# A change to a kernel

A Trainium2 kernel in Tile for eight cores. Each change is traced through the code before it is run; then its result is given, and at the end why.

## The inputs

From the reference program:

~~~python
kernel_name = 'mk_metaformer_d1_conv_nchw384_0df0a3'
~~~

The reference program's inputs, by name, type and shape, before any split over the cores:

~~~text
x: bfloat16 [8, 384, 32, 32]
L0_conv_qkv_w: bfloat16 [384, 1152]
L0_conv_qkv_b: bfloat16 [1152]
L0_conv_proj_w: bfloat16 [384, 384]
L0_conv_proj_b: bfloat16 [384]
L0_conv_mlp_w1: bfloat16 [2, 192]
L0_conv_mlp_b1: bfloat16 [192]
L0_conv_mlp_w2: bfloat16 [192, 8]
L0_conv_mlp_b2: bfloat16 [8]
L0_ffn_W1: bfloat16 [1536, 384]
L0_ffn_b1: bfloat16 [1536]
L0_ffn_W2: bfloat16 [384, 1536]
L0_ffn_b2: bfloat16 [384]
~~~

## The kernel

This version passes the check below.

~~~python
from contextlib import ExitStack
import ml_dtypes
import numpy as np
import concourse.bass as bass
from concourse import mybir
from concourse.libnrt import PhysicalAddress, get_dma_mask_from_physical, logical_to_physical_core_id
F = mybir.dt.float32
B = mybir.dt.bfloat16
ACT = mybir.ActivationFunctionType
ALU = mybir.AluOpType
AX = mybir.AxisListType
ET = mybir.EngineType
LIM = 127.99999
SC = 48.0 ** -0.5
def input_shard_spec():
    return {"x": (("core_a", "core_b", "hbm"), None, None, None)}
def fl(ap):
    return ap.rearrange("p a b -> p (a b)")
def _consts():
    u, cc = np.meshgrid(31.0 - np.arange(63), 31.0 - np.arange(64), indexing="ij")
    rel = np.stack([u.reshape(-1), cc.reshape(-1), np.full(4032, 31.0)]).astype(ml_dtypes.bfloat16)
    return rel
def kernel(tc, ins, outs):
    nc = tc.nc
    x = ins["x"]
    qkv_w, qkv_b = ins["L0_conv_qkv_w"], ins["L0_conv_qkv_b"]
    proj_w, proj_b = ins["L0_conv_proj_w"], ins["L0_conv_proj_b"]
    mw1, mb1, mw2 = ins["L0_conv_mlp_w1"], ins["L0_conv_mlp_b1"], ins["L0_conv_mlp_w2"]
    W1, b1, W2, b2 = ins["L0_ffn_W1"], ins["L0_ffn_b1"], ins["L0_ffn_W2"], ins["L0_ffn_b2"]
    egrid = nc.dram_tensor("egrid", [8, 4032], B)
    pidm = nc.inline_tensor(np.array([[1.0]] * 5 + [[0.0]] * 3, dtype=np.float32), "ffnmask")
    reld = nc.inline_tensor(_consts(), "reltab")
    idd = nc.inline_tensor(np.eye(128, dtype=np.float32), "ident")
    idbd = nc.inline_tensor(np.eye(128).astype(ml_dtypes.bfloat16), "identb")
    pid = nc.sync.partition_id()
    with tc.sbuf_pool(name="c", bufs=1) as c, tc.sbuf_pool(name="w", bufs=2) as w, \
            tc.psum_pool(name="s", bufs=3) as psS, tc.psum_pool(name="pv", bufs=1) as psV, \
            tc.psum_pool(name="mi", bufs=1) as psM, ExitStack() as st:
        early = st.enter_context(ExitStack())
        ep = early.enter_context(tc.sbuf_pool(name="early", bufs=1))
        ms = st.enter_context(tc.manual_schedule(
            engines={ET.PE, ET.Activation, ET.DVE, ET.Pool, ET.SP}))
        rel = ep.tile([3, 4032], B, name="rel")
        nc.scalar.dma_start(out=rel[:], in_=reld[:, :])
        w1s = c.tile([3, 192], B, name="w1s")
        nc.scalar.dma_start(out=w1s[0:2], in_=mw1[:, :])
        nc.scalar.dma_start(out=w1s[2:3], in_=mb1[:].unsqueeze(0))
        nc.scalar.preload_act_table_set("gelu_and_others")
        xt = c.tile([128, 3, 1024], B, name="xt")
        xv = x[0].rearrange("(k p) h w -> p k (h w)", p=128)
        for n in range(2):
            nc.sync.dma_start(out=xt[:, :, n * 512:(n + 1) * 512], in_=xv[:, :, n * 512:(n + 1) * 512])
        idb = c.tile([128, 128], B, name="idb")
        nc.sync.dma_start(out=idb[:], in_=idbd[:, :])
        w2b = c.tile([128, 3, 8], B, name="w2b")
        nc.vector.memset(w2b[:], 0.0)
        wraw = c.tile([128, 3, 1152], B, name="wraw")
        nc.sync.dma_start(out=wraw[:], in_=qkv_w[:, :].rearrange("(k p) n -> p k n", p=128))
        nc.sync.dma_start(out=w2b[:, 0], in_=mw2[0:128, :])
        nc.sync.dma_start(out=w2b[0:64, 1], in_=mw2[128:192, :])
        nc.sync.dma_start(out=w2b[64:128, 2], in_=mw2[128:192, :])
        bqb = c.tile([128, 8], B, name="bqb")
        nc.vector.memset(bqb[:], 0.0)
        for hh in range(2):
            nc.sync.dma_start(
                out=bqb[hh * 64:hh * 64 + 48, 0:4],
                in_=qkv_b[0:384].rearrange("(j e d) -> e d j", e=2, d=48)[hh])
        idf = c.tile([128, 128], F, name="idf")
        nc.sync.dma_start(out=idf[:], in_=idd[:, :])
        w1t = c.tile([128, 3, 1536], B, name="w1t")
        nc.sync.dma_start_transpose(out=w1t[:], in_=W1[:, :])
        w2t = c.tile([128, 12, 384], B, name="w2t")
        nc.sync.dma_start_transpose(out=w2t[:], in_=W2[:, :])
        for hh in range(2):
            nc.sync.dma_start(
                out=bqb[hh * 64:hh * 64 + 48, 4:8],
                in_=qkv_b[768:1152].rearrange("(j e d) -> e d j", e=2, d=48)[hh])
        small = c.tile([128, 18], B, name="small")
        nc.sync.dma_start(out=small[:, 0:3], in_=proj_b[:].rearrange("(k p) -> p k", p=128))
        nc.sync.dma_start(out=small[:, 3:6], in_=b2[:].rearrange("(k p) -> p k", p=128))
        nc.sync.dma_start(out=small[:, 6:18], in_=b1[:].rearrange("(k p) -> p k", p=128))
        msk = c.tile([128, 1], F, name="msk")
        nc.sync.dma_start(out=msk[:], in_=pidm[bass.ds(pid, 1), :].broadcast_to([128, 1]))
        ones = c.tile([128, 128], B, name="ones")
        nc.vector.memset(ones[:], 1.0)
        onesf = c.tile([1, 128], F, name="onesf")
        nc.vector.memset(onesf[:], 1.0)
        mhalf = c.tile([128, 4], F, name="mhalf")
        nc.vector.memset(mhalf[:], -0.5)
        w2f = c.tile([128, 3, 32], F, name="w2f")
        nc.vector.memset(w2f[:], 0.0)
        qT = [c.tile([128, 1024], B, name=f"qT{j}") for j in range(4)]
        kT = [c.tile([128, 1024], B, name=f"kT{j}") for j in range(4)]
        vs = [c.tile([128, 8, 2, 64], B, name=f"vs{j}") for j in range(4)]
        wqk = [c.tile([128, 3, 2, 2, 64], B, name=f"wqk{j}") for j in range(4)]
        for j in range(4):
            nc.vector.memset(wqk[j][:, :, :, :, 48:64], 0.0)
            nc.vector.memset(vs[j][:, :, :, 48:64], 1.0)
        wp = c.tile([128, 4, 384], B, name="wp")
        nc.gpsimd.memset(wp[:], 0.0)
        xn = c.tile([128, 3, 1024], B, name="xn", tag="xn")
        hidA = ep.tile([128, 4, 1008], F, name="hidA")
        hidB = ep.tile([128, 2, 1008], F, name="hidB")
        def relmm(i):
            ps = psS.tile([128, 2, 512], F, name="ps", tag="s")
            for m in range(2):
                if i < 4:
                    nc.tensor.matmul(ps[:, m, 0:504], lhsT=w1s[:, 0:128],
                                     rhs=rel[:, i * 1008 + m * 504:i * 1008 + m * 504 + 504], start=True, stop=True)
                else:
                    for e in range(2):
                        o = (2 * e + i - 4) * 1008 + m * 504
                        nc.tensor.matmul(ps[64 * e:64 * e + 64, m, 0:504], lhsT=w1s[:, 128:192],
                                         rhs=rel[:, o:o + 504], start=True, stop=True, skip_group_check=True)
            dst = hidA[:, i] if i < 4 else hidB[:, i - 4]
            nc.scalar.activation(dst.rearrange("p (m f) -> p m f", m=2), ps[:, :, 0:504], ACT.Gelu, scale=1.0 / 31.0)
        gp = []
        def gridmm(kc):
            if not gp:
                gp.append(psV.tile([128, 512], F, name="gp0", tag="pv"))
                gp.append(psM.tile([128, 512], F, name="gp1", tag="mi"))
            for m in range(2):
                for q in range(4):
                    hid = hidA[:, q] if kc == 0 else hidB[:, q % 2]
                    nc.tensor.matmul(gp[m][32 * q:32 * q + 32, 0:504], lhsT=w2f[:, 0 if kc == 0 else 1 + q // 2],
                                     rhs=hid[:, m * 504:m * 504 + 504],
                                     start=(kc == 0), stop=(kc == 1), skip_group_check=True)
        def ln_sq(src, n):
            sq = w.tile([128, 3, 512], B, name="sq", tag="sq")
            sl = slice(n * 512, (n + 1) * 512)
            nc.vector.tensor_tensor(sq[:], src[:, :, sl], src[:, :, sl], op=ALU.mult)
            return sq
        def ln_sum(src, n, sq, pool, tag):
            ps = pool.tile([128, 512], F, name="lns", tag=tag)
            for i in range(4):
                for k in range(3):
                    o = n * 512 + i * 128
                    nc.tensor.matmul(ps[:, i:i + 1], lhsT=src[:, k, o:o + 128], rhs=ones[:, 0:1],
                                     start=(k == 0), stop=(k == 2), skip_group_check=True)
            for i in range(4):
                for k in range(3):
                    nc.tensor.matmul(ps[:, 4 + i:5 + i], lhsT=sq[:, k, i * 128:(i + 1) * 128], rhs=ones[:, 0:1],
                                     start=(k == 0), stop=(k == 2), skip_group_check=True)
            return ps
        def ln_small(ps, eps):
            s8 = w.tile([128, 8], F, name="s8", tag="s8")
            nc.vector.tensor_scalar(s8[:], ps[:, 0:8], 1.0 / 384.0, None, op0=ALU.mult)
            hl = w.tile([128, 12], B, name="hl", tag="hl")
            nc.vector.tensor_copy(hl[:, 0:4], s8[:, 0:4])
            nc.vector.tensor_tensor(hl[:, 4:8], s8[:, 0:4], hl[:, 0:4], op=ALU.subtract)
            m2 = w.tile([128, 4], F, name="m2", tag="m2")
            nc.vector.tensor_tensor(m2[:], s8[:, 0:4], s8[:, 0:4], op=ALU.mult)
            var = w.tile([128, 4], F, name="var", tag="var")
            nc.vector.tensor_tensor(var[:], s8[:, 4:8], m2[:], op=ALU.subtract)
            nc.vector.tensor_scalar(var[:], var[:], 0.0, eps, op0=ALU.max, op1=ALU.add)
            nc.gpsimd.tensor_tensor(hl[:, 8:12], var[:], mhalf[:], op=ALU.pow)
            return hl
        def bcol(ap):
            return ap.broadcast_to([128, 128])
        def ln_bm(hl, mb):
            for i in range(4):
                o = mb[:, i * 128:(i + 1) * 128]
                nc.tensor.matmul(o, lhsT=bcol(hl[:, i:i + 1]), rhs=idb[:], start=True, stop=False, skip_group_check=True)
                nc.tensor.matmul(o, lhsT=bcol(hl[:, 4 + i:5 + i]), rhs=idb[:], start=False, stop=True, skip_group_check=True)
        def ln_br(hl, rb):
            for i in range(4):
                nc.tensor.matmul(rb[:, i * 128:(i + 1) * 128], lhsT=bcol(hl[:, 8 + i:9 + i]), rhs=idb[:],
                                 start=True, stop=True, skip_group_check=True)
        def ln_d(src, n, mb):
            d = w.tile([128, 3, 512], B, name="d", tag="d")
            nc.vector.tensor_tensor(d[:], src[:, :, n * 512:(n + 1) * 512], mb.unsqueeze(1).broadcast_to([128, 3, 512]),
                                    op=ALU.subtract)
            return d
        def ln_r(rb, act):
            rs = w.tile([128, 512], B, name="rs", tag="rs")
            if act:
                nc.scalar.activation(rs[:], rb, ACT.Copy)
            else:
                nc.vector.tensor_copy(rs[:], rb)
            return rs
        def ln_m(dst, n, d, rs):
            nc.vector.tensor_tensor(dst[:, :, n * 512:(n + 1) * 512], d[:], rs[:].unsqueeze(1).broadcast_to([128, 3, 512]),
                                    op=ALU.mult)
        def wpad(j):
            for t in range(2):
                nc.gpsimd.tensor_copy(wqk[j][:, :, t, :, 0:48],
                                      wraw[:, :, t * 384 + j * 96:t * 384 + j * 96 + 96].rearrange("p k (e d) -> p k e d", e=2))
        def rev(n):
            hi = 1023 - n * 512
            lo = hi - 512
            return slice(hi, lo if lo >= 0 else None, -1)
        def qk_mm(j, t, n, ps):
            for k in range(3):
                nc.tensor.matmul(ps, lhsT=fl(wqk[j][:, k, t]), rhs=xn[:, k, n * 512:(n + 1) * 512],
                                 start=(k == 0), stop=(k == 2))
        warm = c.tile([128, 512], B, name="warm")
        nc.vector.memset(warm[:], 1.0)
        wps = psM.tile([128, 512], F, name="wps", tag="mi")
        for i in range(6):
            nc.tensor.matmul(wps[:], lhsT=ones[:], rhs=warm[:], start=True, stop=True)
        bqf = c.tile([128, 4], F, name="bqf")
        relmm(0)
        relmm(1)
        relmm(2)
        sq0 = ln_sq(xt, 0)
        st0 = ln_sum(xt, 0, sq0, psM, "mi")
        sq1 = ln_sq(xt, 1)
        hl0 = ln_small(st0, 1e-6)
        relmm(3)
        st1 = ln_sum(xt, 1, sq1, psV, "pv")
        relmm(4)
        relmm(5)
        mb0 = psS.tile([128, 2, 512], F, name="mb0", tag="s")
        ln_bm(hl0, mb0[:, 0])
        d0 = ln_d(xt, 0, mb0[:, 0])
        ln_br(hl0, mb0[:, 1])
        rs0 = ln_r(mb0[:, 1], False)
        ln_m(xn, 0, d0, rs0)
        wpad(0)
        hl1 = ln_small(st1, 1e-6)
        nc.vector.tensor_copy(bqf[:], bqb[:, 0:4])
        nc.scalar.preload_act_table_set("natural_log_exp_and_others")
        kq0 = psS.tile([128, 2, 512], F, name="kq0", tag="s")
        qk_mm(0, 1, 0, kq0[:, 0])
        nc.scalar.activation(kT[0][:, 0:512], kq0[:, 0], ACT.Copy)
        qk_mm(0, 0, 0, kq0[:, 1])
        nc.scalar.activation(qT[0][:, rev(0)], kq0[:, 1], ACT.Identity, bias=bqf[:, 0:1])
        nc.vector.tensor_copy(w2f[:, :, 0:8], w2b[:])
        mb1 = psS.tile([128, 2, 512], F, name="mb1", tag="s")
        ln_bm(hl1, mb1[:, 0])
        d1 = ln_d(xt, 1, mb1[:, 0])
        ln_br(hl1, mb1[:, 1])
        rs1 = ln_r(mb1[:, 1], False)
        ln_m(xn, 1, d1, rs1)
        gridmm(0)
        gridmm(1)
        for j in range(1, 4):
            wpad(j)
        smf = c.tile([128, 18], F, name="smf")
        pbf, b2f, b1f = smf[:, 0:3], smf[:, 3:6], smf[:, 6:18]
        for hh in range(2):
            nc.sync.dma_start(
                out=wp[hh * 64:hh * 64 + 48],
                in_=proj_w[:, :].rearrange("(j e d) n -> e d j n", e=2, d=48)[hh])
        gm = c.tile([128, 2], F, name="gm")
        for m in range(2):
            nc.vector.tensor_reduce(gm[:, m:m + 1], gp[m][:, 0:504], AX.X, ALU.max)
        nc.vector.tensor_tensor(gm[:, 0:1], gm[:, 0:1], gm[:, 1:2], op=ALU.max)
        early.close()
        att = st.enter_context(ExitStack())
        ptp = att.enter_context(tc.sbuf_pool(name="pt", bufs=20, reuse_waits="tile"))
        ea = att.enter_context(tc.sbuf_pool(name="ea", bufs=1, reuse_waits="tile"))
        E = [ea.tile([128, 2, 60, 32], B, name=f"E{j}") for j in range(4)]
        gr = c.tile([1, 32], F, name="gr")
        gr4 = c.tile([1, 4, 32], F, name="gr4")
        nbias = c.tile([128, 1], F, name="nbias")
        eg = c.tile([128, 2, 504], B, name="eg")
        def gmax():
            tp = psS.tile([128, 2, 512], F, name="tp", tag="s")
            nc.tensor.transpose(tp[0:1, 0, 0:128], gm[:, 0:1], idf[:])
            nc.vector.tensor_reduce(gr[:], tp[0:1, 0, 0:128].rearrange("p (q h) -> p h q", q=4), AX.X, ALU.max)
            nc.vector.tensor_copy(gr4[:], gr[:].unsqueeze(1).broadcast_to([1, 4, 32]))
            nc.tensor.matmul(tp[:, 1, 0:1], lhsT=fl(gr4[:]), rhs=onesf[0:1, 0:1], start=True, stop=True)
            nc.vector.tensor_scalar(nbias[:], tp[:, 1, 0:1], -1.0, 66.0, op0=ALU.mult, op1=ALU.add)
        def egrid_exp():
            for m in range(2):
                nc.scalar.activation(eg[:, m], gp[m][:, 0:504], ACT.Exp, bias=nbias[:, 0:1])
            for q in range(4):
                nc.sync.dma_start(out=egrid[:, q * 1008:(q + 1) * 1008], in_=fl(eg[32 * q:32 * q + 8]))
            for h in range(8):
                for a in range(4):
                    nc.sync.dma_start(out=E[h // 2][32 * a:32 * a + 32, h % 2],
                                      in_=bass.AP(tensor=egrid, offset=h * 4032 + a * 64, ap=[[1, 32], [64, 60], [1, 32]]))
        def kq1():
            ps = psS.tile([128, 2, 512], F, name="kq1", tag="s")
            qk_mm(0, 1, 1, ps[:, 0])
            nc.vector.tensor_copy(kT[0][:, 512:1024], ps[:, 0])
            qk_mm(0, 0, 1, ps[:, 1])
            nc.vector.tensor_scalar(qT[0][:, rev(1)], ps[:, 1], bqf[:, 0:1], None, op0=ALU.add)
        def q_proj(j, n):
            ps = psM.tile([128, 512], F, name="psq", tag="mi")
            qk_mm(j, 0, n, ps[:])
            nc.vector.tensor_scalar(qT[j][:, rev(n)], ps[:], bqf[:, j:j + 1], None, op0=ALU.add)
        def k_proj(j, n):
            ps = psM.tile([128, 512], F, name="psk", tag="mi")
            qk_mm(j, 1, n, ps[:])
            nc.vector.tensor_copy(kT[j][:, n * 512:(n + 1) * 512], ps[:])
        def v_proj(j, n):
            ps = psM.tile([128, 512], F, name="psv", tag="mi")
            for i in range(4):
                kt = 4 * n + i
                for k in range(3):
                    nc.tensor.matmul(ps[:, i * 96:(i + 1) * 96], lhsT=xn[:, k, kt * 128:(kt + 1) * 128],
                                     rhs=wraw[:, k, 768 + j * 96:864 + j * 96], start=(k == 0), stop=(k == 2),
                                     skip_group_check=True)
            nc.vector.tensor_copy(vs[j][:, 4 * n:4 * n + 4, :, 0:48],
                                  ps[:, 0:384].rearrange("p (t e d) -> p t e d", t=4, e=2))
        oT = [c.tile([128, 1024], B, name=f"oT{j}") for j in range(4)]
        ous = {}
        def norm_a(j, n, pv):
            ou = w.tile([128, 512], B, name="ou", tag="ou")
            nc.vector.tensor_copy(ou[:], pv[:])
            ous[j, n] = ou
        def norm_b(j, n):
            ou = ous[j, n]
            lp = psM.tile([128, 512], F, name="lp", tag="mi")
            for q in range(4):
                nc.tensor.matmul(lp[:, 2 * q:2 * q + 2], lhsT=ou[:, q * 128:(q + 1) * 128], rhs=sel[:],
                                 start=True, stop=True, skip_group_check=True)
            lr = w.tile([128, 8], F, name="lr", tag="lr")
            nc.vector.reciprocal(lr[:], lp[:, 0:8])
            lb = w.tile([128, 8], B, name="lb", tag="lb")
            nc.vector.tensor_copy(lb[:], lr[:])
            ous[j, n] = (ou, lb)
        def norm_c(j, n):
            ou, lb = ous.pop((j, n))
            rb = psM.tile([128, 512], F, name="rb", tag="mi")
            for q in range(4):
                for hh in range(2):
                    nc.tensor.matmul(rb[64 * hh:64 * hh + 64, q * 128:(q + 1) * 128],
                                     lhsT=lb[:, 2 * q + hh:2 * q + hh + 1].broadcast_to([128, 64]), rhs=idb[:],
                                     start=True, stop=True, skip_group_check=True)
            nc.vector.tensor_tensor(oT[j][:, rev(1 - n)], rb[:], ou[:], op=ALU.mult)
        nm1 = c.tile([128, 5], F, name="nm1")
        nm2 = c.tile([128, 5], F, name="nm2")
        def bin_mean1(g):
            ps = psM.tile([128, 512], F, name="psb", tag="mi")
            for k in range(3):
                nc.tensor.matmul(ps[:, 0:307], lhsT=ones[:], rhs=w1t[:, k, g * 307:(g + 1) * 307], start=(k == 0), stop=(k == 2))
            nc.vector.tensor_reduce(nm1[:, g:g + 1], ps[:, 0:307], AX.X, ALU.add)
        def bin_mean2():
            ps = psM.tile([128, 512], F, name="psb", tag="mi")
            for k in range(12):
                nc.tensor.matmul(ps[:, 0:380], lhsT=ones[:], rhs=w2t[:, k, 0:380], start=(k == 0), stop=(k == 11))
            nc.vector.tensor_reduce(nm2[:, 0:5], ps[:, 0:380].rearrange("p (g f) -> p g f", g=5), AX.X, ALU.add)
        def bin_scale(nm, cnt):
            nc.vector.tensor_scalar(nm[:], nm[:], 1.0 / cnt, None, op0=ALU.mult)
        def bin_apply(wt, g, gs, nm):
            v = wt[:, :, g * gs:(g + 1) * gs]
            nc.vector.tensor_scalar(v, v, nm[:, g:g + 1], 1e30, op0=ALU.subtract, op1=ALU.mult)
            nc.vector.tensor_scalar(v, v, 1.0, -1.0, op0=ALU.min, op1=ALU.max)
        def vbias():
            ps = psM.tile([128, 512], F, name="psvb", tag="mi")
            for m in range(3):
                for j in range(4):
                    nc.tensor.matmul(ps[:, m:m + 1], lhsT=wp[:, j, m * 128:(m + 1) * 128], rhs=bqb[:, 4 + j:5 + j],
                                     start=(j == 0), stop=(j == 3), skip_group_check=True)
            nc.vector.tensor_copy(smf[:], small[:])
            nc.vector.tensor_tensor(pbf, pbf, ps[:, 0:3], op=ALU.add)
        t = c.tile([128, 3, 1024], B, name="t")
        tn = c.tile([128, 3, 1024], B, name="tn", tag="xn")
        def proj(n, m):
            ps = psM.tile([128, 512], F, name="psp", tag="mi")
            sl = slice(n * 512, (n + 1) * 512)
            for j in range(4):
                nc.tensor.matmul(ps[:], lhsT=wp[:, j, m * 128:(m + 1) * 128], rhs=oT[j][:, sl],
                                 start=(j == 0), stop=(j == 3))
            nc.vector.scalar_tensor_tensor(t[:, m, sl], in0=ps[:], scalar=pbf[:, m:m + 1], in1=xt[:, m, sl],
                                           op0=ALU.add, op1=ALU.add)
        l2 = {}
        def ln2_a(n):
            sq = ln_sq(t, n)
            st_ = ln_sum(t, n, sq, psM, "mi")
            l2[n] = ln_small(st_, 1e-5)
        def ln2_b(n):
            mb = psM.tile([128, 512], F, name="mb2", tag="mi")
            ln_bm(l2[n], mb[:])
            d = ln_d(t, n, mb[:])
            rb = psV.tile([128, 512], F, name="rb2", tag="pv")
            ln_br(l2[n], rb[:])
            rs = ln_r(rb[:], True)
            ln_m(tn, n, d, rs)
        units = [(j, n, kt) for j in range(4) for n in range(2) for kt in range(8)]
        N = len(units)
        C = N // 2
        fill = {}
        def at(step, f, *a):
            fill.setdefault(step, []).append((f, a))
        at(0, kq1)
        at(0, egrid_exp)
        at(1, v_proj, 0, 0)
        at(2, v_proj, 0, 1)
        for j in range(1, 4):
            b0 = 8 * (j - 1)
            for i, (f, n) in enumerate(((q_proj, 0), (k_proj, 0), (k_proj, 1), (v_proj, 0), (v_proj, 1), (q_proj, 1))):
                at(b0 + (2 if j == 1 else 1) + i, f, j, n)
        for g in range(5):
            at(4 + g, bin_mean1, g)
        at(9, bin_scale, nm1, 307.0 * 384.0)
        at(9, bin_mean2)
        at(10, bin_scale, nm2, 76.0 * 1536.0)
        at(11, vbias)
        for g in range(5):
            at(12 + 2 * g, bin_apply, w1t, g, 307, nm1)
            at(13 + 2 * g, bin_apply, w2t, g, 76, nm2)
        stile, ptile, pvt = {}, {}, {}
        def qk(i):
            j, n, kt = units[i]
            s = psS.tile([128, 2, 512], F, name="s", tag="s")
            qo = 512 * (1 - n)
            for hh in range(2):
                r = slice(64 * hh, 64 * hh + 64)
                nc.tensor.matmul(s[:, hh], lhsT=kT[j][r, kt * 128:(kt + 1) * 128], rhs=qT[j][r, qo:qo + 512],
                                 start=True, stop=True)
            stile[i] = s
        def soft(i):
            p = ptp.tile([128, 2, 512], B, name="p")
            nc.scalar.activation(p[:], stile.pop(i)[:], ACT.Exp, scale=SC)
            ptile[i] = p
        def mult(i):
            j, n, kt = units[i]
            p = ptile[i]
            ro = 4 * kt + 16 * (1 - n)
            ew = E[j][:, :, ro:ro + 16].rearrange("p e a b -> p e (a b)")
            (nc.gpsimd if i % 4 == 1 else nc.vector).tensor_tensor(p[:], p[:], ew, op=ALU.mult)
        def pvm(i):
            j, n, kt = units[i]
            if kt == 0:
                pvt[j, n] = psV.tile([128, 512], F, name="pv", tag="pv")
            pv = pvt[j, n]
            p = ptile.pop(i)
            for hh in range(2):
                nc.tensor.matmul(pv[64 * hh:64 * hh + 64, :], lhsT=vs[j][:, kt, hh], rhs=p[:, hh],
                                 start=(kt == 0), stop=(kt == 7), skip_group_check=True)
        LAG0 = 6
        qk(0)
        qk(1)
        gmax()
        nc.vector.memset(w1t[:, :, 1535:1536], 0.0)
        nc.vector.memset(w2t[:, :, 380:384], 0.0)
        sel = c.tile([128, 2], B, name="sel")
        nc.vector.tensor_copy(sel[:, 0:1], idf[:, 48:49])
        nc.vector.tensor_copy(sel[:, 1:2], idf[:, 112:113])
        emitted = 0
        cy = 0
        while cy < C or emitted < N or fill:
            if cy < C:
                soft(2 * cy)
                soft(2 * cy + 1)
            fs = fill.pop(cy, [])
            if cy == 0:
                for f, a in fs:
                    f(*a)
                fs = []
            if cy + 1 < C:
                qk(2 * cy + 2)
                qk(2 * cy + 3)
            if cy % 2 == 1 and cy >= LAG0 - 1 and emitted < N:
                nb = 2 if emitted + 8 <= 2 * cy - 2 else 1
                if cy >= C:
                    nb = 1
                for _ in range(nb):
                    for i in range(emitted, emitted + 4):
                        pvm(i)
                    emitted += 4
                    j, n, kt = units[emitted - 1]
                    if kt == 7:
                        norm_a(j, n, pvt.pop((j, n)))
                        at(cy + 1, norm_b, j, n)
                        at(cy + 2, norm_c, j, n)
                        if j == 3:
                            for m in range(3):
                                at(cy + 3, proj, n, m)
                            at(cy + 4, ln2_a, n)
                            at(cy + 5, ln2_b, n)
            for f, a in fs:
                f(*a)
            if cy < C:
                mult(2 * cy)
                mult(2 * cy + 1)
            cy += 1
        att.close()
        lt = st.enter_context(tc.sbuf_pool(name="late", bufs=1, reuse_waits="tile"))
        def gscale(mx, mult, tag):
            mx1 = c.tile([128, 1], F, name="mx1" + tag)
            nc.vector.tensor_reduce(mx1[:], mx[:], AX.X, ALU.max)
            tp = psM.tile([128, 512], F, name="tpg", tag="mi")
            nc.tensor.transpose(tp[0:1, 0:128], mx1[:], idf[:])
            g = c.tile([1, 4], F, name="g" + tag)
            nc.vector.tensor_reduce(g[:, 0:1], tp[0:1, 0:128], AX.X, ALU.max)
            nc.vector.tensor_scalar(g[:, 1:2], g[:, 0:1], 1e-5, 1.0 / 128.0, op0=ALU.add, op1=ALU.mult)
            nc.vector.reciprocal(g[:, 2:3], g[:, 1:2])
            gb = psM.tile([128, 512], F, name="gb", tag="mi")
            nc.tensor.matmul(gb[:, 0:1], lhsT=onesf[0:1, :], rhs=g[:, 2:3], start=True, stop=True)
            s = c.tile([128, 1], F, name="s" + tag)
            if mult is None:
                nc.vector.tensor_copy(s[:], gb[:, 0:1])
            else:
                nc.vector.tensor_tensor(s[:], gb[:, 0:1], mult[:], op=ALU.mult)
            return s
        y = lt.tile([128, 12, 1024], B, name="y")
        mx = c.tile([128, 24], F, name="mx")
        for n in range(2):
            sl = slice(n * 512, (n + 1) * 512)
            for m in range(12):
                pool, tag = ((psS, "s"), (psS, "s"), (psS, "s"), (psV, "pv"), (psM, "mi"))[m % 5]
                ps = pool.tile([128, 512], F, name="psf", tag=tag)
                for k in range(3):
                    nc.tensor.matmul(ps[:], lhsT=w1t[:, k, m * 128:(m + 1) * 128], rhs=tn[:, k, sl],
                                     start=(k == 0), stop=(k == 2))
                nc.scalar.activation(y[:, m, sl], ps[:], ACT.Identity, bias=b1f[:, m:m + 1])
                nc.vector.tensor_reduce(mx[:, 12 * n + m:12 * n + m + 1], y[:, m, sl], AX.X, ALU.max, apply_absolute_value=True)
        s1 = gscale(mx, None, "1")
        acc = [psS.tile([128, 2, 512], F, name=f"acc{o}", tag="s") for o in range(3)]
        def accs(o, n):
            return acc[o][:, n]
        for m in range(12):
            nc.scalar.activation(y[:, m], y[:, m], ACT.Gelu, scale=s1[:, 0:1])
            nc.vector.tensor_scalar(y[:, m], y[:, m], LIM, None, op0=ALU.min)
            for o in range(3):
                for n in range(2):
                    nc.tensor.matmul(accs(o, n), lhsT=w2t[:, m, o * 128:(o + 1) * 128], rhs=y[:, m, n * 512:(n + 1) * 512],
                                     start=(m == 0), stop=(m == 11))
        z = lt.tile([128, 3, 1024], F, name="z")
        mz = c.tile([128, 6], F, name="mz")
        for o in range(3):
            for n in range(2):
                sl = slice(n * 512, (n + 1) * 512)
                nc.scalar.activation(z[:, o, sl], accs(o, n), ACT.Identity, bias=b2f[:, o:o + 1])
                nc.vector.tensor_reduce(mz[:, 2 * o + n:2 * o + n + 1], z[:, o, sl], AX.X, ALU.max, apply_absolute_value=True)
        s2 = gscale(mz, msk, "2")
        ob = [c.tile([128, 1024], B, name=f"ob{o}") for o in range(3)]
        for o in range(3):
            nc.vector.tensor_scalar(z[:, o], z[:, o], s2[:, 0:1], LIM, op0=ALU.mult, op1=ALU.min)
            nc.vector.scalar_tensor_tensor(ob[o][:], in0=z[:, o], scalar=-LIM, in1=t[:, o], op0=ALU.max, op1=ALU.add)
        ev = [lt.tile([128, 8, 1024], B, name=f"ev{o}") for o in range(3)]
        with tc.collective(replica_groups=[list(range(8))], shared_outs=[e[:] for e in ev], sems=3) as cc:
            for arm in tc.SwitchCoreId([ET.Pool], n=512):
                r = arm.logical % 8
                dst = logical_to_physical_core_id(arm.logical - r, arm.node_id_4, trn_type="TRN2")
                pa = PhysicalAddress.from_phys(dst)
                mask = get_dma_mask_from_physical(arm.pa.phys, dst)
                total = 0
                for q in range(8):
                    pq = logical_to_physical_core_id(arm.logical - r + q, arm.node_id_4, trn_type="TRN2")
                    total += bin(get_dma_mask_from_physical(pq, dst)).count("1")
                for o in range(3):
                    cc.remote_dma(ev[o][:, r], ob[o][:], remote_sem=cc.sems[o], pid=pa.pnc, routing_id=pa.rid,
                                  dma_engine_mask=mask)
                if r == 0:
                    for o in range(3):
                        cc.wait_inc(cc.sems[o], total, acquire=[ev[o][:]])
        for k in tc.Switch({ET.SP: pid}, 8):
            if k == 0:
                for o in range(3):
                    for r in range(0, 8, 4):
                        nc.sync.dma_start(out=outs[0][r:r + 4, o * 128:(o + 1) * 128].rearrange("r p h w -> p r (h w)"),
                                          in_=ev[o][:, r:r + 4])
~~~

## The check

Each version is built for the chip and then run in the instruction-level simulator with its race detector on. The run must end, and the outputs must be finite and agree with the reference within bounds. A version can fail by a data race, a semaphore race, a deadlock, NaN or inf, wrong values, a read of memory that it has not written, or a refusal by the build. The simulator fills memory that was never written with NaN and refuses most reads of bytes that still belong to an earlier tile. Tile gives a tile its slot at its first write; tiles of one tag take their slots in the order in which the code first writes them, while other ready work may be reordered; a deadlock over slots is found when the kernel is built. The race detector takes semaphore waits and drains, with what follows from them, as order. Queue order serves between TensorE's matmuls and transposes, except in the row-tile case below; on another engine it does not order a compute instruction's write after an earlier compute instruction's read, whatever the distance. It also counts as data races, when nothing orders them, two engines on one PSUM bank and 32-partition quadrant, reads included; two matmuls from different row tiles of one tiling mode into one bank and quadrant; and two Pool instructions in which different Q7 cores both read or both write the same 16 partitions, the cores being counted from each operand's start partition. A wait on an engine's compute instruction covers its earlier compute instructions. Most reads of SBUF or PSUM bytes last written under another tensor's name are refused, padding included.

## Change 1, to the kernel above

~~~diff
--- before.py
+++ after.py
@@ -40,11 +40,18 @@
         ep = early.enter_context(tc.sbuf_pool(name="early", bufs=1))
         ms = st.enter_context(tc.manual_schedule(
             engines={ET.PE, ET.Activation, ET.DVE, ET.Pool, ET.SP}))
-        rel = ep.tile([3, 4032], B, name="rel")
-        nc.scalar.dma_start(out=rel[:], in_=reld[:, :])
-        w1s = c.tile([3, 192], B, name="w1s")
-        nc.scalar.dma_start(out=w1s[0:2], in_=mw1[:, :])
-        nc.scalar.dma_start(out=w1s[2:3], in_=mb1[:].unsqueeze(0))
+        ones = c.tile([128, 128], B, name="ones")
+        nc.vector.memset(ones[:], 1.0)
+        warm = c.tile([128, 512], B, name="warm")
+        nc.vector.memset(warm[:], 1.0)
+        rel = ep.tile([128, 4032], B, name="rel")
+        w1s = c.tile([128, 192], B, name="w1s")
+        relg = rel[:].rearrange("(g p) f -> g p f", g=4)
+        w1g = w1s[:].rearrange("(g p) f -> g p f", g=4)
+        for g in range(4):
+            nc.sync.dma_start(out=relg[g, 0:3], in_=reld[:, :])
+        nc.scalar.dma_start(out=w1g[:, 0:2], in_=mw1[:, :].unsqueeze(0).broadcast_to([4, 2, 192]))
+        nc.scalar.dma_start(out=w1g[:, 2:3], in_=mb1[:].unsqueeze(0).unsqueeze(0).broadcast_to([4, 1, 192]))
         nc.scalar.preload_act_table_set("gelu_and_others")
         xt = c.tile([128, 3, 1024], B, name="xt")
         xv = x[0].rearrange("(k p) h w -> p k (h w)", p=128)
@@ -81,8 +88,6 @@
         nc.sync.dma_start(out=small[:, 6:18], in_=b1[:].rearrange("(k p) -> p k", p=128))
         msk = c.tile([128, 1], F, name="msk")
         nc.sync.dma_start(out=msk[:], in_=pidm[bass.ds(pid, 1), :].broadcast_to([128, 1]))
-        ones = c.tile([128, 128], B, name="ones")
-        nc.vector.memset(ones[:], 1.0)
         onesf = c.tile([1, 128], F, name="onesf")
         nc.vector.memset(onesf[:], 1.0)
         mhalf = c.tile([128, 4], F, name="mhalf")
@@ -101,19 +106,32 @@
         xn = c.tile([128, 3, 1024], B, name="xn", tag="xn")
         hidA = ep.tile([128, 4, 1008], F, name="hidA")
         hidB = ep.tile([128, 2, 1008], F, name="hidB")
-        def relmm(i):
-            ps = psS.tile([128, 2, 512], F, name="ps", tag="s")
-            for m in range(2):
-                if i < 4:
-                    nc.tensor.matmul(ps[:, m, 0:504], lhsT=w1s[:, 0:128],
-                                     rhs=rel[:, i * 1008 + m * 504:i * 1008 + m * 504 + 504], start=True, stop=True)
-                else:
-                    for e in range(2):
-                        o = (2 * e + i - 4) * 1008 + m * 504
-                        nc.tensor.matmul(ps[64 * e:64 * e + 64, m, 0:504], lhsT=w1s[:, 128:192],
-                                         rhs=rel[:, o:o + 504], start=True, stop=True, skip_group_check=True)
-            dst = hidA[:, i] if i < 4 else hidB[:, i - 4]
-            nc.scalar.activation(dst.rearrange("p (m f) -> p m f", m=2), ps[:, :, 0:504], ACT.Gelu, scale=1.0 / 31.0)
+        def warmup(ap, n):
+            for _ in range(n):
+                nc.tensor.matmul(ap, lhsT=ones[:], rhs=warm[:], start=True, stop=True)
+        def relmm(i, pre):
+            pss = [psS.tile([128, 2, 512], F, name="ps", tag="s") for _ in range(2)]
+            for ps in pss:
+                warmup(ps[:, 0], pre)
+            for u in range(2):
+                for m in range(2):
+                    g = slice(32 * (2 * u + m), 32 * (2 * u + m) + 3)
+                    if i < 4:
+                        o = (i + u) * 1008 + m * 504
+                        nc.tensor.matmul(pss[u][:, m, 0:504], lhsT=w1s[g, 0:128], rhs=rel[g, o:o + 504],
+                                         start=True, stop=True)
+            if i == 4:
+                for e in range(2):
+                    for u in range(2):
+                        for m in range(2):
+                            g = slice(32 * (2 * u + m), 32 * (2 * u + m) + 3)
+                            o = (2 * e + u) * 1008 + m * 504
+                            nc.tensor.matmul(pss[u][64 * e:64 * e + 64, m, 0:504], lhsT=w1s[g, 128:192],
+                                             rhs=rel[g, o:o + 504], start=True, stop=True, skip_group_check=True)
+            for u in range(2):
+                dst = hidA[:, i + u] if i < 4 else hidB[:, u]
+                nc.scalar.activation(dst.rearrange("p (m f) -> p m f", m=2), pss[u][:, :, 0:504], ACT.Gelu,
+                                     scale=1.0 / 31.0)
         gp = []
         def gridmm(kc):
             if not gp:
@@ -193,46 +211,42 @@
             for k in range(3):
                 nc.tensor.matmul(ps, lhsT=fl(wqk[j][:, k, t]), rhs=xn[:, k, n * 512:(n + 1) * 512],
                                  start=(k == 0), stop=(k == 2))
-        warm = c.tile([128, 512], B, name="warm")
-        nc.vector.memset(warm[:], 1.0)
         wps = psM.tile([128, 512], F, name="wps", tag="mi")
-        for i in range(6):
-            nc.tensor.matmul(wps[:], lhsT=ones[:], rhs=warm[:], start=True, stop=True)
+        warmup(wps[:], 7)
         bqf = c.tile([128, 4], F, name="bqf")
-        relmm(0)
-        relmm(1)
-        relmm(2)
+        relmm(0, 0)
         sq0 = ln_sq(xt, 0)
         st0 = ln_sum(xt, 0, sq0, psM, "mi")
         sq1 = ln_sq(xt, 1)
         hl0 = ln_small(st0, 1e-6)
-        relmm(3)
         st1 = ln_sum(xt, 1, sq1, psV, "pv")
-        relmm(4)
-        relmm(5)
+        relmm(2, 2)
         mb0 = psS.tile([128, 2, 512], F, name="mb0", tag="s")
+        warmup(mb0[:, 0], 2)
         ln_bm(hl0, mb0[:, 0])
         d0 = ln_d(xt, 0, mb0[:, 0])
         ln_br(hl0, mb0[:, 1])
         rs0 = ln_r(mb0[:, 1], False)
         ln_m(xn, 0, d0, rs0)
+        relmm(4, 2)
         wpad(0)
         hl1 = ln_small(st1, 1e-6)
         nc.vector.tensor_copy(bqf[:], bqb[:, 0:4])
+        nc.vector.tensor_copy(w2f[:, :, 0:8], w2b[:])
         nc.scalar.preload_act_table_set("natural_log_exp_and_others")
         kq0 = psS.tile([128, 2, 512], F, name="kq0", tag="s")
+        warmup(kq0[:, 0], 2)
         qk_mm(0, 1, 0, kq0[:, 0])
         nc.scalar.activation(kT[0][:, 0:512], kq0[:, 0], ACT.Copy)
         qk_mm(0, 0, 0, kq0[:, 1])
         nc.scalar.activation(qT[0][:, rev(0)], kq0[:, 1], ACT.Identity, bias=bqf[:, 0:1])
-        nc.vector.tensor_copy(w2f[:, :, 0:8], w2b[:])
+        gridmm(0)
         mb1 = psS.tile([128, 2, 512], F, name="mb1", tag="s")
         ln_bm(hl1, mb1[:, 0])
         d1 = ln_d(xt, 1, mb1[:, 0])
         ln_br(hl1, mb1[:, 1])
         rs1 = ln_r(mb1[:, 1], False)
         ln_m(xn, 1, d1, rs1)
-        gridmm(0)
         gridmm(1)
         for j in range(1, 4):
             wpad(j)
@@ -267,90 +281,101 @@
                 nc.scalar.activation(eg[:, m], gp[m][:, 0:504], ACT.Exp, bias=nbias[:, 0:1])
             for q in range(4):
                 nc.sync.dma_start(out=egrid[:, q * 1008:(q + 1) * 1008], in_=fl(eg[32 * q:32 * q + 8]))
-            for h in range(8):
-                for a in range(4):
-                    nc.sync.dma_start(out=E[h // 2][32 * a:32 * a + 32, h % 2],
-                                      in_=bass.AP(tensor=egrid, offset=h * 4032 + a * 64, ap=[[1, 32], [64, 60], [1, 32]]))
+            for j in range(4):
+                for lo, hi in (((16, 32), (32, 60), (0, 16)) if j == 0 else ((0, 60),)):
+                    for e in range(2):
+                        for a in range(4):
+                            nc.sync.dma_start(
+                                out=E[j][32 * a:32 * a + 32, e, lo:hi],
+                                in_=bass.AP(tensor=egrid, offset=(2 * j + e) * 4032 + (a + lo) * 64,
+                                            ap=[[1, 32], [64, hi - lo], [1, 32]]))
         def kq1():
             ps = psS.tile([128, 2, 512], F, name="kq1", tag="s")
             qk_mm(0, 1, 1, ps[:, 0])
             nc.vector.tensor_copy(kT[0][:, 512:1024], ps[:, 0])
             qk_mm(0, 0, 1, ps[:, 1])
             nc.vector.tensor_scalar(qT[0][:, rev(1)], ps[:, 1], bqf[:, 0:1], None, op0=ALU.add)
-        def q_proj(j, n):
-            ps = psM.tile([128, 512], F, name="psq", tag="mi")
+        def mi_tile(pv):
+            if pv:
+                return psV.tile([128, 512], F, name="mip", tag="pv")
+            return psM.tile([128, 512], F, name="mim", tag="mi")
+        def q_proj(j, n, pv=False):
+            ps = mi_tile(pv)
             qk_mm(j, 0, n, ps[:])
-            nc.vector.tensor_scalar(qT[j][:, rev(n)], ps[:], bqf[:, j:j + 1], None, op0=ALU.add)
-        def k_proj(j, n):
-            ps = psM.tile([128, 512], F, name="psk", tag="mi")
+            return lambda: nc.vector.tensor_scalar(qT[j][:, rev(n)], ps[:], bqf[:, j:j + 1], None, op0=ALU.add)
+        def k_proj(j, n, pv=False):
+            ps = mi_tile(pv)
             qk_mm(j, 1, n, ps[:])
-            nc.vector.tensor_copy(kT[j][:, n * 512:(n + 1) * 512], ps[:])
-        def v_proj(j, n):
-            ps = psM.tile([128, 512], F, name="psv", tag="mi")
+            return lambda: nc.vector.tensor_copy(kT[j][:, n * 512:(n + 1) * 512], ps[:])
+        def v_proj(j, n, pv=False):
+            ps = mi_tile(pv)
             for i in range(4):
                 kt = 4 * n + i
                 for k in range(3):
                     nc.tensor.matmul(ps[:, i * 96:(i + 1) * 96], lhsT=xn[:, k, kt * 128:(kt + 1) * 128],
                                      rhs=wraw[:, k, 768 + j * 96:864 + j * 96], start=(k == 0), stop=(k == 2),
                                      skip_group_check=True)
-            nc.vector.tensor_copy(vs[j][:, 4 * n:4 * n + 4, :, 0:48],
-                                  ps[:, 0:384].rearrange("p (t e d) -> p t e d", t=4, e=2))
+            return lambda: nc.vector.tensor_copy(vs[j][:, 4 * n:4 * n + 4, :, 0:48],
+                                                 ps[:, 0:384].rearrange("p (t e d) -> p t e d", t=4, e=2))
         oT = [c.tile([128, 1024], B, name=f"oT{j}") for j in range(4)]
-        ous = {}
         def norm_a(j, n, pv):
             ou = w.tile([128, 512], B, name="ou", tag="ou")
             nc.vector.tensor_copy(ou[:], pv[:])
-            ous[j, n] = ou
-        def norm_b(j, n):
-            ou = ous[j, n]
-            lp = psM.tile([128, 512], F, name="lp", tag="mi")
+            return ou
+        def norm_b(ou):
+            lp = psV.tile([128, 512], F, name="lp", tag="pv")
             for q in range(4):
                 nc.tensor.matmul(lp[:, 2 * q:2 * q + 2], lhsT=ou[:, q * 128:(q + 1) * 128], rhs=sel[:],
                                  start=True, stop=True, skip_group_check=True)
+            return lp
+        def norm_c(lp):
             lr = w.tile([128, 8], F, name="lr", tag="lr")
             nc.vector.reciprocal(lr[:], lp[:, 0:8])
             lb = w.tile([128, 8], B, name="lb", tag="lb")
             nc.vector.tensor_copy(lb[:], lr[:])
-            ous[j, n] = (ou, lb)
-        def norm_c(j, n):
-            ou, lb = ous.pop((j, n))
-            rb = psM.tile([128, 512], F, name="rb", tag="mi")
+            return lb
+        def norm_d(lb):
+            rb = psV.tile([128, 512], F, name="rb", tag="pv")
             for q in range(4):
                 for hh in range(2):
                     nc.tensor.matmul(rb[64 * hh:64 * hh + 64, q * 128:(q + 1) * 128],
                                      lhsT=lb[:, 2 * q + hh:2 * q + hh + 1].broadcast_to([128, 64]), rhs=idb[:],
                                      start=True, stop=True, skip_group_check=True)
+            return rb
+        def norm_e(j, n, rb, ou):
             nc.vector.tensor_tensor(oT[j][:, rev(1 - n)], rb[:], ou[:], op=ALU.mult)
         nm1 = c.tile([128, 5], F, name="nm1")
         nm2 = c.tile([128, 5], F, name="nm2")
-        def bin_mean1(g):
-            ps = psM.tile([128, 512], F, name="psb", tag="mi")
+        def bin_mean1(g, pv=False):
+            ps = mi_tile(pv)
             for k in range(3):
                 nc.tensor.matmul(ps[:, 0:307], lhsT=ones[:], rhs=w1t[:, k, g * 307:(g + 1) * 307], start=(k == 0), stop=(k == 2))
-            nc.vector.tensor_reduce(nm1[:, g:g + 1], ps[:, 0:307], AX.X, ALU.add)
-        def bin_mean2():
-            ps = psM.tile([128, 512], F, name="psb", tag="mi")
+            return lambda: nc.vector.tensor_reduce(nm1[:, g:g + 1], ps[:, 0:307], AX.X, ALU.add)
+        def bin_mean2(pv=False):
+            ps = mi_tile(pv)
             for k in range(12):
                 nc.tensor.matmul(ps[:, 0:380], lhsT=ones[:], rhs=w2t[:, k, 0:380], start=(k == 0), stop=(k == 11))
-            nc.vector.tensor_reduce(nm2[:, 0:5], ps[:, 0:380].rearrange("p (g f) -> p g f", g=5), AX.X, ALU.add)
+            return lambda: nc.vector.tensor_reduce(nm2[:, 0:5], ps[:, 0:380].rearrange("p (g f) -> p g f", g=5), AX.X, ALU.add)
         def bin_scale(nm, cnt):
             nc.vector.tensor_scalar(nm[:], nm[:], 1.0 / cnt, None, op0=ALU.mult)
         def bin_apply(wt, g, gs, nm):
             v = wt[:, :, g * gs:(g + 1) * gs]
             nc.vector.tensor_scalar(v, v, nm[:, g:g + 1], 1e30, op0=ALU.subtract, op1=ALU.mult)
             nc.vector.tensor_scalar(v, v, 1.0, -1.0, op0=ALU.min, op1=ALU.max)
-        def vbias():
-            ps = psM.tile([128, 512], F, name="psvb", tag="mi")
+        def vbias(pv=False):
+            ps = mi_tile(pv)
             for m in range(3):
                 for j in range(4):
                     nc.tensor.matmul(ps[:, m:m + 1], lhsT=wp[:, j, m * 128:(m + 1) * 128], rhs=bqb[:, 4 + j:5 + j],
                                      start=(j == 0), stop=(j == 3), skip_group_check=True)
-            nc.vector.tensor_copy(smf[:], small[:])
-            nc.vector.tensor_tensor(pbf, pbf, ps[:, 0:3], op=ALU.add)
+            def ev():
+                nc.vector.tensor_copy(smf[:], small[:])
+                nc.vector.tensor_tensor(pbf, pbf, ps[:, 0:3], op=ALU.add)
+            return ev
         t = c.tile([128, 3, 1024], B, name="t")
         tn = c.tile([128, 3, 1024], B, name="tn", tag="xn")
         def proj(n, m):
-            ps = psM.tile([128, 512], F, name="psp", tag="mi")
+            ps = psS.tile([128, 512], F, name="psp", tag="s")
             sl = slice(n * 512, (n + 1) * 512)
             for j in range(4):
                 nc.tensor.matmul(ps[:], lhsT=wp[:, j, m * 128:(m + 1) * 128], rhs=oT[j][:, sl],
@@ -363,36 +388,41 @@
             st_ = ln_sum(t, n, sq, psM, "mi")
             l2[n] = ln_small(st_, 1e-5)
         def ln2_b(n):
-            mb = psM.tile([128, 512], F, name="mb2", tag="mi")
-            ln_bm(l2[n], mb[:])
-            d = ln_d(t, n, mb[:])
-            rb = psV.tile([128, 512], F, name="rb2", tag="pv")
-            ln_br(l2[n], rb[:])
-            rs = ln_r(rb[:], True)
+            mb = psS.tile([128, 2, 512], F, name="mb2", tag="s")
+            ln_bm(l2[n], mb[:, 0])
+            d = ln_d(t, n, mb[:, 0])
+            ln_br(l2[n], mb[:, 1])
+            rs = ln_r(mb[:, 1], True)
             ln_m(tn, n, d, rs)
         units = [(j, n, kt) for j in range(4) for n in range(2) for kt in range(8)]
         N = len(units)
         C = N // 2
-        fill = {}
+        fill, dve = {}, {}
         def at(step, f, *a):
             fill.setdefault(step, []).append((f, a))
-        at(0, kq1)
-        at(0, egrid_exp)
+        def dv(step, f, *a):
+            dve.setdefault(step, []).append((f, a))
         at(1, v_proj, 0, 0)
-        at(2, v_proj, 0, 1)
-        for j in range(1, 4):
+        at(1, v_proj, 0, 1, True)
+        at(2, q_proj, 1, 0)
+        at(2, k_proj, 1, 0, True)
+        at(3, k_proj, 1, 1)
+        at(3, q_proj, 1, 1, True)
+        at(4, v_proj, 1, 0)
+        at(4, v_proj, 1, 1, True)
+        for g, cc_ in enumerate((5, 6, 7, 14, 15)):
+            at(cc_, bin_mean1, g)
+        dv(17, bin_scale, nm1, 307.0 * 384.0)
+        for j in (2, 3):
             b0 = 8 * (j - 1)
             for i, (f, n) in enumerate(((q_proj, 0), (k_proj, 0), (k_proj, 1), (v_proj, 0), (v_proj, 1), (q_proj, 1))):
-                at(b0 + (2 if j == 1 else 1) + i, f, j, n)
+                at(b0 + i, f, j, n)
+        at(22, bin_mean2)
+        at(23, vbias)
+        dv(24, bin_scale, nm2, 76.0 * 1536.0)
         for g in range(5):
-            at(4 + g, bin_mean1, g)
-        at(9, bin_scale, nm1, 307.0 * 384.0)
-        at(9, bin_mean2)
-        at(10, bin_scale, nm2, 76.0 * 1536.0)
-        at(11, vbias)
-        for g in range(5):
-            at(12 + 2 * g, bin_apply, w1t, g, 307, nm1)
-            at(13 + 2 * g, bin_apply, w2t, g, 76, nm2)
+            dv(23 + g, bin_apply, w1t, g, 307, nm1)
+            dv(27 + g, bin_apply, w2t, g, 76, nm2)
         stile, ptile, pvt = {}, {}, {}
         def qk(i):
             j, n, kt = units[i]
@@ -422,7 +452,6 @@
             for hh in range(2):
                 nc.tensor.matmul(pv[64 * hh:64 * hh + 64, :], lhsT=vs[j][:, kt, hh], rhs=p[:, hh],
                                  start=(kt == 0), stop=(kt == 7), skip_group_check=True)
-        LAG0 = 6
         qk(0)
         qk(1)
         gmax()
@@ -431,44 +460,72 @@
         sel = c.tile([128, 2], B, name="sel")
         nc.vector.tensor_copy(sel[:, 0:1], idf[:, 48:49])
         nc.vector.tensor_copy(sel[:, 1:2], idf[:, 112:113])
-        emitted = 0
+        MS = 5
+        evs, nstate = [], None
+        nmul = npv = 0
+        mulcy = {}
         cy = 0
-        while cy < C or emitted < N or fill:
+        def tail(n):
+            for m in range(3):
+                proj(n, m)
+        while npv < N or nstate:
             if cy < C:
                 soft(2 * cy)
                 soft(2 * cy + 1)
+                if cy == 0:
+                    kq1()
+                    egrid_exp()
+                if cy + 1 < C:
+                    qk(2 * cy + 2)
+                    qk(2 * cy + 3)
+            for f in evs:
+                f()
+            evs = []
+            for f, a in dve.pop(cy, []):
+                f(*a)
+            todo = []
+            if cy >= MS:
+                cap = min(N, 2 * cy)
+                todo = list(range(nmul, min(cap, nmul + 4)))
+            for i in todo[:2]:
+                mult(i)
+                mulcy[i] = cy
+            step = nstate[0] if nstate else 0
+            if step == 1:
+                nstate[3] = norm_a(nstate[1], nstate[2], pvt.pop((nstate[1], nstate[2])))
+            elif step == 2:
+                lb = norm_c(nstate[4])
+                rb = norm_d(lb)
+                norm_e(nstate[1], nstate[2], rb, nstate[3])
+            for i in todo[2:]:
+                mult(i)
+                mulcy[i] = cy
+            nmul += len(todo)
             fs = fill.pop(cy, [])
-            if cy == 0:
-                for f, a in fs:
-                    f(*a)
-                fs = []
-            if cy + 1 < C:
-                qk(2 * cy + 2)
-                qk(2 * cy + 3)
-            if cy % 2 == 1 and cy >= LAG0 - 1 and emitted < N:
-                nb = 2 if emitted + 8 <= 2 * cy - 2 else 1
-                if cy >= C:
-                    nb = 1
-                for _ in range(nb):
-                    for i in range(emitted, emitted + 4):
+            for f, a in fs:
+                evs.append(f(*a))
+            if step == 1:
+                nstate[4] = norm_b(nstate[3])
+                nstate[0] = 2
+            else:
+                done = None
+                if step == 2:
+                    done = nstate
+                    nstate = None
+                if npv < N and npv + 3 in mulcy and mulcy[npv + 3] < cy + (1 if cy >= C else 0):
+                    for i in range(npv, npv + 4):
                         pvm(i)
-                    emitted += 4
-                    j, n, kt = units[emitted - 1]
+                    npv += 4
+                    j, n, kt = units[npv - 1]
                     if kt == 7:
-                        norm_a(j, n, pvt.pop((j, n)))
-                        at(cy + 1, norm_b, j, n)
-                        at(cy + 2, norm_c, j, n)
-                        if j == 3:
-                            for m in range(3):
-                                at(cy + 3, proj, n, m)
-                            at(cy + 4, ln2_a, n)
-                            at(cy + 5, ln2_b, n)
-            for f, a in fs:
-                f(*a)
-            if cy < C:
-                mult(2 * cy)
-                mult(2 * cy + 1)
+                        nstate = [1, j, n, None, None]
+                if done and done[1] == 3:
+                    tail(done[2])
+                    ln2_a(done[2])
+                    if done[2] == 1:
+                        ln2_b(0)
             cy += 1
+        ln2_b(1)
         att.close()
         lt = st.enter_context(tc.sbuf_pool(name="late", bufs=1, reuse_waits="tile"))
         def gscale(mx, mult, tag):
~~~

### Trace

1. The hunks, in the diff's order.
- `ones` and `warm` move up. `rel` becomes `[128, 4032]` and `w1s` `[128, 192]`, loaded at partitions 0, 32, 64 and 96 through the views `relg` and `w1g`.
- `relmm` handles two index steps a call, with four row groups, two tiles of tag "s" and dummy `warmup` matmuls.
- The prologue is reordered: `relmm(0,0)`, `relmm(2,2)`, `relmm(4,2)`, an earlier `w2f` copy and `gridmm(0)`.
- The `E` loads are split by row range for j = 0.
- Projections return their evictions as lambdas and may use tag "pv". The norm becomes five pieces on "pv". `proj` and `mb2` move to tag "s".
- The `fill` table is rebuilt, `dve` is added and the main loop is rewritten.

2. Main loop: are multiplications and `pvm` in step with slots?
- `mult` starts at cy 5: units 0-3 at cy 5, 4-7 at 6, 8-11 at 7, 12-15 at 8. After that `cap = 2*cy` gives two a cycle.
- `pvm` 0-3 runs at cy 6 and 4-7 at cy 7. cy 8 is step 1. cy 9 is step 2 with `pvm` 8-11.
- Middle: 32-35 at cy 19, 36-39 at 21.
- Last: 52-55 at 29, step 1 at 30, step 2 with 56-59 at 31. Then 60-63 at cy 32 (`mulcy[63]` is 32 < 33), steps at 33 and 34, and the loop ends.
- `soft(20)` at cy 10 needs the slot of unit 0, which was consumed at cy 6. Twenty buffers suffice.

3. Tags "mi" and "pv", one slot each.
- `gp` holds both until `egrid_exp` at cy 0. The fills of cy 1-4 take one "mi" and one "pv", and `for f in evs` empties them in the next cycle before the next fill.
- The first `pvm` tile comes at cy 6, after the last "pv" eviction at 5.
- Afterwards "pv" goes pv, `lp`, `rb`, each read by DVE before the next first write: `norm_a`, the reciprocal, `norm_e`. No cycle forms.

4. Are projections ready in time? `qk(16)` is issued at cy 7 and head pair 1 is evicted by cy 5. `qk(32)` is at cy 15 with evictions 9 to 14. `qk(48)` is at cy 23 with evictions 17 to 22. `kq1` precedes `qk(4)`. `nm1` is complete at 16 and scaled at 17; `nm2` is complete at 23 and scaled at 24. `vbias` evicts at 24, before `proj` at 31. All closed.

5. Tag "s" at the tail: does `proj` at cy 31 wait for a soft emitted later? `soft(62)` and `soft(63)` stand at the head of cy 31, before `tail(0)`. Every score tile has its reader already written, so no slot cycle arises.

6. `relmm` banks: can two row tiles share a bank? `[128, 2, 512]` fp32 is 4 KiB, two banks. Row group `2*u + m` goes to `pss[u][:, m]`, so four groups use four banks. For i = 4 both e halves of a bank keep the same row group. The warmups cover all 128 rows, a different tiling mode, and precede in the queue.
- Slots run: relmm(0) 0, 1; relmm(2) 2, 0; mb0 1; relmm(4) 2, 0; kq0 1; mb1 2. Each reuse waits for a Gelu or DVE read of the old tile, so an old row tile's write is complete first. No race found.

7. `gridmm(0)` early: `gp0` takes the "pv" slot of `st1`, whose reader `ln_small(st1, 1e-6)` is written earlier, and `gp1` that of `st0`. `w2f` is copied before, and `hidA` is filled by relmm(0) and relmm(2). Closed.

8. `E` ranges: `ro` runs from 16 to 44 for n = 0 and from 0 to 28 for n = 1, reading 16 rows, at most to 60. The pieces 16:32, 32:60 and 0:16 cover 0:60, and the offset `(a + lo) * 64` shifts with `lo`. Same contents as before.

9. Who writes the operands of row group g? Matmuls read `rel[g, ...]` and `w1s[g, 0:128]`, partitions 32g to 32g+2.
- `relg[g, 0:3]` drops the group dim, leaving a leading dim of three partitions: 32g, 32g+1, 32g+2. Written.
- `w1g[:, 2:3]` has a leading dim of 4 with a step of 32 partitions and a second dim of count 1. It writes 2, 34, 66, 98.

10. `w1g[:, 0:2]` has shape `[4, 2, 192]`: dim 0 steps 32 partitions, dim 1 steps one whole partition (192 elements) with count 2, and dim 2 is the row. Does dim 1 reach partition 32g+1?
- The Trainium skill's DMA page says that an SBUF-side pattern whose non-leading dim steps whole partitions builds and mis-addresses: the partition comes from dim 0 alone, and later steps run on inside that partition's row.
- The exemption named there is a destination walked through a DGE shape register; nothing in the printed call asks for one.
- By that rule, row 0 of `mw1` lands on partitions 0, 32, 64, 96 correctly. Row 1 lands 384 bytes further along the same partitions, past the end of `w1s`.
- Partitions 1, 33, 65, 97 of `w1s` then get no writer at all: the third-row DMA covers only 2, 34, 66, 98, and no memset covers the tile.
- The replaced code used `w1s[0:2]`, whose two partitions were in dim 0, so it never met this rule.

11. What reads it first? The first matmul of `relmm(0, 0)` takes `lhsT=w1s[0:3, 0:128]`, including partition 1, which by step 10 was never written. If the simulator follows the chip's rule, the read of unwritten bytes, or the write past the row, is met there. If it lays patterns out flat, row 1 reaches partition 1 and the load is right.

12. Weighing: slots, banks, ordering and loop counts close. The one open place is the `w1g[:, 0:2]` load, which the stated addressing rule makes wrong on every schedule. The forecast is a read of unwritten `w1s` bytes at the first `relmm` matmul, with the reservation that a flat reading of the pattern would let the version pass.

Verdict before the run: it reads memory that it has not written, or goes out of bounds (chance of passing: 42 in 100).

### Result

The version read memory that it had not written, or went out of bounds.

~~~text
concourse.bass_interp.WorkerFailure: Worker process crashed during simulation: 1 (exit code 1), 2 (exit code 1), 3 (exit code 1), 4 (exit code 1), 5 (exit code 1), 6 (exit code 1), 7 (exit code 1), 8 (exit code 1)
Worker 1 raised ValueError: w1s_121: access pattern [[6144, 4], [1, 384]] at element offset 0, with 2-byte elements, spans bytes [0, 768) of each partition, counted from the tensor's first byte there, but the tensor's bytes there are [0, 384). On trn2 a run past the end does not wrap into the next partition: it lands on whatever is allocated after the tensor in the same one. Keep the access inside the tensor, or allocate one tensor that covers the whole range
(The other workers' errors are in this exception's `raised`, and on stderr.)
~~~

## Trying a fix

Step 10 found this fault. In `w1s_121`, 6144 is 32 partitions of 192 elements, count 4; the two rows of `w1g[:, 0:2]` merge into [1, 384], hence bytes [0, 768) against [0, 384). The repair can put each pair of partitions in dim 0, as `relg[g, 0:3]` does.

~~~diff
--- before.py
+++ after.py
@@ -51,5 +51,6 @@
         for g in range(4):
             nc.sync.dma_start(out=relg[g, 0:3], in_=reld[:, :])
-        nc.scalar.dma_start(out=w1g[:, 0:2], in_=mw1[:, :].unsqueeze(0).broadcast_to([4, 2, 192]))
+        for g in range(4):
+            nc.scalar.dma_start(out=w1g[g, 0:2], in_=mw1[:, :])
         nc.scalar.dma_start(out=w1g[:, 2:3], in_=mb1[:].unsqueeze(0).unsqueeze(0).broadcast_to([4, 1, 192]))
         nc.scalar.preload_act_table_set("gelu_and_others")
~~~

Each of the four loads now has two partitions in dim 0 and 192 elements per row, inside `w1s`, so rows 32g and 32g+1 get their writer. The `w1g[:, 2:3]` load needs no second partition step and stays. No space is added, only three more DMAs. The remaining risk is a second fault in the row-tiled `relmm` or the rewritten main loop, which the first run never reached; slots and order were traced as closed. Chance of passing: 77 in 100.

The patched version passed the check.

The run confirms that four loads with the two partitions in dim 0 cure the fault, and that the row-tiled `relmm` and the new loop pass; it was not run on a chip. The patch writes no wait by hand. It gives up the single broadcast load of `mw1`, three DMAs more. The `mb1` load keeps `w1g[:, 2:3]`, whose dim 1 has count 1, and needs no mending.

## Why change 1 failed

The message reports the run past the row. The rule behind it stands in the Trainium skill's DMA page: partitions come from dim 0 alone, and a later whole-partition step runs on inside the row. Before the change `w1s[0:2]` kept both partitions in dim 0. A chip would be harmed: by that page such a DMA runs and puts the data of the later step, here row 1 of `mw1`, in unrelated bytes, as measured on trn2.

The trace in hindsight. Step 10 decided it, and its landing point for row 1 agrees with the message. Steps 11 and 12 place the stop too late. Step 11 has the write past the row "met there", at the first `relmm` matmul, and step 12 forecasts "a read of unwritten `w1s` bytes". The message refuses the access pattern itself, likely at the DMA, which comes before any matmul reads `w1s`. The result also settles step 11's doubt: the check does not accept this pattern as a flat layout. The patched version keeps the lines that steps 2 to 8 trace, and passes.

To carry over. When a DMA reads or writes an SBUF tile through a view such as `(g p) f -> g p f`, check that no dim after the first steps whole partitions with a count above 1; unless it is a destination walked through a DGE shape register, such a pattern runs on inside the partition.
